# Reordered schedule for the mixing product, the feature product and the last group, with the first feature product issued before the block sums exist

A Trainium2 kernel in Tile, reviewed for correctness before it was run.

## The reference

~~~python
import numpy as np
import jax
import jax.numpy as jnp
def _softmax(x, axis=-1):
    return jax.nn.softmax(x, axis=axis)
def _gelu(x):
    return jax.nn.gelu(x, approximate=True)
def _silu(x):
    return jax.nn.silu(x)
def _sigmoid(x):
    return jax.nn.sigmoid(x)
def _layernorm(x, axis=-1, eps=1e-5):
    m = jnp.mean(x, axis=axis, keepdims=True)
    v = jnp.var(x, axis=axis, keepdims=True)
    return (x - m) / jnp.sqrt(v + eps)
def _scatter_add(tgt, idx, src, axis=0):
    return tgt.at[idx].add(src)
def _segment_sum(src, seg, n):
    return jax.ops.segment_sum(src, seg, n)
kernel_name = 'mk_adj_seq_d2_adj_512_3ed22e'
def setup_inputs(seed: int = 0):
    np.random.seed(seed)
    _w = jnp.asarray
    def _rec_inputs():
        import jax
        import jax.numpy as jnp
        _gk = jax.random.key(seed)
        x = 7.22e-05 + 1 * jax.random.normal(jax.random.fold_in(_gk, 1), (64, 256, 512), jnp.float32)
        _a = jax.random.bernoulli(jax.random.fold_in(_gk, 2), 0.03125, (64, 256, 256))
        _a = jnp.logical_or(_a, jnp.swapaxes(_a, -1, -2))
        _a = jnp.logical_or(_a, jnp.eye(256, dtype=bool))
        _af = _a.astype(jnp.float32)
        adj = _af
        return x, adj
    x, adj = _rec_inputs()
    def _L0_gnn_setup():
        import jax, jax.numpy as jnp
        import numpy as np
        BS, N, H = (8, 2048, 512)
        NEG_INF = -1000000000.0
        LEAKY_SLOPE = 0.01
        key = jax.random.key(seed)
        ks = jax.random.split(key, 8)
        feats = jax.random.normal(ks[0], (BS, N, H), dtype=jnp.float32)
        adj = jax.random.randint(ks[1], (BS, N, N), 0, 2).astype(jnp.float32)
        adj = jnp.maximum(adj, jnp.eye(N, dtype=jnp.float32)[None])
        s = 1.0 / np.sqrt(H)
        return {'feats': feats, 'adj_mat': adj, 'fc_w': jax.random.normal(ks[2], (H, H), dtype=jnp.float32) * s, 'fc_b': jax.random.normal(ks[3], (H,), dtype=jnp.float32) * s, 'q_w': jax.random.normal(ks[4], (1, H), dtype=jnp.float32) * s, 'q_b': jax.random.normal(ks[5], (1,), dtype=jnp.float32) * s, 'k_w': jax.random.normal(ks[6], (1, H), dtype=jnp.float32) * s, 'k_b': jax.random.normal(ks[7], (1,), dtype=jnp.float32) * s}
    _L0_gnn_all = _L0_gnn_setup()
    _L0_gnn_in = {k: v for k, v in _L0_gnn_all.items() if k in ('fc_w', 'fc_b', 'q_w', 'q_b', 'k_w', 'k_b', )}
    del _L0_gnn_all
    def _L1_gnn_setup():
        import jax, jax.numpy as jnp
        import numpy as np
        NUM_HEADS = 8
        EPS = 1e-09
        key = jax.random.key(seed)
        ks = jax.random.split(key, 8)
        B, N, D = (2, 2048, 512)
        s = 1.0 / np.sqrt(D)
        x = jax.random.normal(ks[0], (B, N, D), dtype=jnp.float32)
        adjacency = jax.random.uniform(ks[1], (B, N, N), dtype=jnp.float32)
        W_q = jax.random.normal(ks[2], (D, D), dtype=jnp.float32) * s
        W_k = jax.random.normal(ks[3], (D, D), dtype=jnp.float32) * s
        W_v = jax.random.normal(ks[4], (D, D), dtype=jnp.float32) * s
        b_q = jnp.zeros((D,), jnp.float32)
        b_k = jnp.zeros((D,), jnp.float32)
        b_v = jnp.zeros((D,), jnp.float32)
        w_g = jax.random.normal(ks[5], (2 * D,), dtype=jnp.float32) * (1.0 / np.sqrt(2 * D))
        b_g = jnp.zeros((), jnp.float32)
        return {'x': x, 'adjacency': adjacency, 'W_q': W_q, 'b_q': b_q, 'W_k': W_k, 'b_k': b_k, 'W_v': W_v, 'b_v': b_v, 'w_g': w_g, 'b_g': b_g}
    _L1_gnn_all = _L1_gnn_setup()
    _L1_gnn_in = {k: v for k, v in _L1_gnn_all.items() if k in ('W_q', 'b_q', 'W_k', 'b_k', 'W_v', 'b_v', 'w_g', 'b_g', )}
    del _L1_gnn_all
    return {
        "x": x,
        "adj": adj,
        "L0_gnn_fc_w": _L0_gnn_in["fc_w"],
        "L0_gnn_fc_b": _L0_gnn_in["fc_b"],
        "L0_gnn_q_w": _L0_gnn_in["q_w"],
        "L0_gnn_q_b": _L0_gnn_in["q_b"],
        "L0_gnn_k_w": _L0_gnn_in["k_w"],
        "L0_gnn_k_b": _L0_gnn_in["k_b"],
        "L1_gnn_W_q": _L1_gnn_in["W_q"],
        "L1_gnn_b_q": _L1_gnn_in["b_q"],
        "L1_gnn_W_k": _L1_gnn_in["W_k"],
        "L1_gnn_b_k": _L1_gnn_in["b_k"],
        "L1_gnn_W_v": _L1_gnn_in["W_v"],
        "L1_gnn_b_v": _L1_gnn_in["b_v"],
        "L1_gnn_w_g": _L1_gnn_in["w_g"],
        "L1_gnn_b_g": _L1_gnn_in["b_g"],
    }
def reference(x, adj, L0_gnn_fc_w, L0_gnn_fc_b, L0_gnn_q_w, L0_gnn_q_b, L0_gnn_k_w, L0_gnn_k_b, L1_gnn_W_q, L1_gnn_b_q, L1_gnn_W_k, L1_gnn_b_k, L1_gnn_W_v, L1_gnn_b_v, L1_gnn_w_g, L1_gnn_b_g):
    import jax
    import jax.numpy as jnp
    def _L0_gnn_ref(feats, adj_mat, fc_w, fc_b, q_w, q_b, k_w, k_b):
        import jax, jax.numpy as jnp
        import numpy as np
        BS, N, H = (8, 2048, 512)
        NEG_INF = -1000000000.0
        LEAKY_SLOPE = 0.01
        feat_proj = jnp.einsum('bnh,oh->bno', feats, fc_w) + fc_b
        q = jnp.einsum('bnh,oh->bno', feat_proj, q_w) + q_b
        k = jnp.einsum('bnh,oh->bno', feat_proj, k_w) + k_b
        logits = q + jnp.swapaxes(k, 2, 1)
        masked = logits + (1.0 - adj_mat) * NEG_INF
        masked = jnp.where(masked >= 0, masked, LEAKY_SLOPE * masked)
        atten = jax.nn.softmax(masked, axis=-1)
        out = jnp.einsum('bnm,bmh->bnh', atten, feat_proj)
        return out + feats
    def _L1_gnn_ref(x, adjacency, W_q, b_q, W_k, b_k, W_v, b_v, w_g, b_g):
        import jax, jax.numpy as jnp
        import numpy as np
        NUM_HEADS = 8
        EPS = 1e-09
        B, N, D = x.shape
        H = NUM_HEADS
        hd = D // H
        Q = (x @ W_q + b_q).reshape(B, N, H, hd)
        K = (x @ W_k + b_k).reshape(B, N, H, hd)
        V = (x @ W_v + b_v).reshape(B, N, H, hd)
        scores = jnp.einsum('bihd,bjhd->bhij', Q, K) / jnp.sqrt(jnp.float32(hd))
        a = x @ w_g[:D]
        c = x @ w_g[D:]
        soul_bias = a[:, :, None] + c[:, None, :] + b_g
        scores = scores + (soul_bias + jnp.log(adjacency + EPS))[:, None, :, :]
        attn = jax.nn.softmax(scores, axis=-1)
        out = jnp.einsum('bhij,bjhd->bihd', attn, V).reshape(B, N, D)
        return out + x
    x = _L0_gnn_ref(x, adj, L0_gnn_fc_w, L0_gnn_fc_b, L0_gnn_q_w, L0_gnn_q_b, L0_gnn_k_w, L0_gnn_k_b)
    x = _L1_gnn_ref(x, adj, L1_gnn_W_q, L1_gnn_b_q, L1_gnn_W_k, L1_gnn_b_k, L1_gnn_W_v, L1_gnn_b_v, L1_gnn_w_g, L1_gnn_b_g)
    return x
~~~

## The kernel before

This version gave wrong values:

~~~text
output 0 (64, 256, 512): relative error 4.918e-02 (under 2e-2 is asked for); farthest at (63, 181, 187): -2.315614938735962 for 1.313657522201538
~~~

Parts that the change does not touch are left out, as marked.

~~~python
from contextlib import ExitStack
import concourse.bass as bass
import concourse.tile as tile
from concourse import act_sets
from concourse import mybir
from concourse.bass import ts
from concourse.masks import make_identity
from concourse._compat import with_exitstack
F32 = mybir.dt.float32
I32 = mybir.dt.int32
AF = mybir.ActivationFunctionType
ALU = mybir.AluOpType
AX = mybir.AxisListType
ENGINES = {getattr(mybir.EngineType, e) for e in ("PE", "DVE", "Activation", "Pool", "SP")}
P = 128
LOWEST = -3.4028234663852886e38
R_LOW, R_HIGH = 1e-20, 1e25
@with_exitstack
def kernel_body(
    ctx: ExitStack,
    tc: tile.TileContext,
    x: bass.AP,
# ... lines 23 to 38 left out
):
    nc = tc.nc
    NB, N, D = x.shape
    NH = 8
    HD = D // NH
    B = 32
    RS = P // 4
    NC = D // P
    TPG = N // P
    GP = 2
    T = GP * TPG
    TOK = GP * N
    NG = NB // GP
    SCALE = 1.0 / HD**0.5
    HALF = D // 2
# ... lines 54 to 56 left out
    const = ctx.enter_context(tc.tile_pool(name="const", bufs=1))
# ... lines 58 to 63 left out
    ident = const.tile([P, P], F32, tag="ident", name="ident")
    make_identity(nc, ident)
    eps = const.tile([P, 1], F32, tag="eps", name="eps")
    nc.gpsimd.memset(eps, 1e-9)
    minus = const.tile([P, 1], F32, tag="minus", name="minus")
    nc.gpsimd.memset(minus, -1.0)
    def column(src, tag, pool=const, q=nc.sync):
        t = pool.tile([P, NC], F32, tag=tag, name=tag)
        q.dma_start(t, src.rearrange("(c p) -> p c", p=P))
        return t
    def row(src, tag, pool=const):
        n = src.shape[0]
        t = pool.tile([P, n], F32, tag=tag, name=tag)
        nc.sync.dma_start(t, src.unsqueeze(0).to_broadcast([P, n]))
        return t
    def weights(src, tag, pool):
        t = pool.tile([P, NC, D], F32, tag=tag, name=tag)
        nc.sync.dma_start(t, src.rearrange("(c p) d -> p c d", p=P))
        return t
    def transposed_weights(w, pool, take, copy):
        t = pool.tile([P, NC, D], F32, tag="fcT", name="fcT")
# ... lines 85 to 90 left out
    wk_row = const.tile([P, D], F32, tag="wk_row", name="wk_row")
    wq_row = const.tile([P, D], F32, tag="wq_row", name="wq_row")
    kqc = const.tile([P, 1], F32, tag="kqc", name="kqc")
    NR, NCHECK = 6, 3
    recip0 = const.tile([P, NG, T], F32, tag="recip0", name="recip0")
    recip1 = const.tile([P, NR, GP, NC, N // B], F32, tag="recip1", name="recip1")
    def fast():
        main = ExitStack()
        with main:
            one = main.enter_context(tc.tile_pool(name="one", bufs=1))
            wts = main.enter_context(tc.tile_pool(name="wts", bufs=1))
            two = main.enter_context(tc.tile_pool(name="two", bufs=2))
            four = main.enter_context(tc.tile_pool(name="four", bufs=4))
            eight = main.enter_context(tc.tile_pool(name="eight", bufs=8))
            ps = main.enter_context(
                tc.tile_pool(name="ps", bufs=8, space=bass.MemoryType.PSUM)
            )
            written = []
            def bank(name, whole=True):
                written.append(whole)
                return ps.tile([P, 512], F32, tag="bank", name=name)
# ... lines 112 to 114 left out
            dram = main.enter_context(
                tc.tile_pool(name="dram", bufs=2, space=bass.MemoryType.DRAM)
            )
            drams = main.enter_context(
                tc.tile_pool(name="drams", bufs=4, space=bass.MemoryType.DRAM)
            )
            def load_adj(g):
                a_sb = one.tile([P, TPG, GP * N // B, B], F32, tag="adj", name=f"adj_{g}")
# ... lines 123 to 128 left out
            def load_x(g):
                x_sb = one.tile([P, T, D], F32, tag="x", name=f"x_{g}")
                nc.sync.dma_start(x_sb, xf[ts(g, TOK), :].rearrange("(t p) d -> p t d", p=P))
                return x_sb
            ones = const.tile([P, 2, RS], F32, tag="ones", name="ones")
# ... lines 134 to 136 left out
            every = const.tile([P, P], F32, tag="every", name="every")
# ... lines 138 to 141 left out
            fc_nat = one.tile([P, T, D], F32, tag="xT", name="fc_nat")
            for c in range(NC):
                nc.scalar.dma_start(fc_nat[:, c, :], fc_w[ts(c, P), :])
            def rows_of_chunks(vectors, name, tag):
                t = one.tile([NC * len(vectors), P], F32, tag=tag, name=name)
# ... lines 147 to 155 left out
            cols_0 = const.tile([P, 3 * NC], F32, tag="cols_0", name="cols_0")
            cols_1 = const.tile([P, 2 * NC], F32, tag="cols_1", name="cols_1")
# ... lines 158 to 168 left out
            def rows_of_x():
# ... lines 170 to 175 left out
                rows = one.tile([2, D], F32, tag="junk", name="rows_qk_sb")
# ... lines 177 to 186 left out
            def constant():
                both = two.tile([P, NC], F32, tag="c", name="qk_col")
                part = two.tile([P, 2, T], F32, tag="part", name="qk_fcb")
# ... lines 190 to 200 left out
            def constants_of_projections():
# ... lines 202 to 210 left out
                rows = two.tile([P, HALF], F32, tag="xt", name="pc_rows")
# ... lines 212 to 221 left out
                return add
            def block(w, r, c):
                return w[:, 2 * r : 2 * r + 2, c * HALF : (c + 1) * HALF]
            def blocks_of_weights(w, name):
                a11, a12, a21, a22 = (block(w, f, o) for o, f in ((0, 0), (0, 1), (1, 0), (1, 1)))
                s = wts.tile([P, 3, 2, HALF], F32, tag=f"{name}_s", name=f"{name}_s")
# ... lines 228 to 238 left out
            def blocks_of_tokens(xT, name):
# ... lines 240 to 242 left out
                s = one.tile([P, 4, 2, N], F32, tag="tb", name=name)
# ... lines 244 to 248 left out
            def blocks_of_x1(xp, name):
# ... lines 250 to 256 left out
                s = one.tile([P, 4, TPG * HALF], F32, tag="tb", name=name)
# ... lines 258 to 260 left out
                xc = one.tile([P, 3, TPG * HALF], F32, tag="xT", name=f"{name}_c")
                def issue(n):
                    nc.vector.tensor_tensor(t[n], *sums[n], ALU.subtract)
                def copy(n):
                    nc.scalar.copy(place(xc[:, n]), (given[0], given[2], given[3])[n])
                def moving(b):
# ... lines 267 to 272 left out
            class Product:
# ... lines 274 to 309 left out
                def keep(self, src, o, n):
                    s = four.tile([P, 2, HALF], F32, tag="s", name=f"{self.name}_s{n}")
                    self.read(s, src, o)
                    return s
                def sum(self, o, k, src, s):
                    dst = self.out(o, k)
                    nc.vector.tensor_tensor(dst, self.like(src, dst), self.like(s, dst), ALU.add)
                def p1(self):
                    self.r = self.fresh(1)
                def keep_1(self):
                    if not self.onto:
                        self.s1 = self.keep(self.r, 0, 1)
                        return
                    self.r1 = whole_bank(f"{self.name}_2").rearrange("p (m k) -> p m k", m=2)
                    nc.scalar.copy(self.r1, self.r)
                def p2(self):
                    if self.onto:
                        self.add(2, self.r1, False)
                    else:
                        self.r1 = self.fresh(2)
                def sum_00(self):
                    if self.onto:
                        self.read(self.out(0, 0), self.r1, 0)
                    else:
                        self.sum(0, 0, self.r1, self.s1)
                def p6(self):
                    self.add(6, self.r, False)
                    self.s2 = self.keep(self.r, 1, 2)
                def p7(self):
                    self.r2 = self.fresh(7)
                def p5(self):
                    self.add(5, self.r, False)
                    self.s4 = self.keep(self.r, 1, 4)
                def sum_11(self):
                    self.sum(1, 1, self.r2, self.s4)
                def p3(self):
                    self.add(3, self.r, False)
                    self.read(self.out(0, 1), self.r, 0)
                def p4(self):
                    self.add(4, self.r2, False)
                def sum_10(self):
                    self.sum(1, 0, self.r2, self.s2)
            class Mixed(Product):
                def __init__(self, name, a, b, out, r):
                    super().__init__(name, a, b, out, True)
                    self.recip = r
                def keep(self, src, o, n):
                    k = n // 4
                    s = four.tile([P, 2, HALF], F32, tag="s", name=f"{self.name}_s{n}")
                    for m in range(2):
                        nc.scalar.mul(s[:, m], src[:, m], self.recip[:, TPG * m + k : TPG * m + k + 1])
                    if n == 4:
                        nc.gpsimd.tensor_tensor(self.out(0, k), s, self.out(0, k), ALU.add)
                    nc.gpsimd.tensor_tensor(s, s, self.out(o, k), ALU.add)
                    return s
                def sum(self, o, k, src, s):
                    dst = self.out(o, k)
                    for m in range(2):
                        nc.vector.scalar_tensor_tensor(
                            dst[:, m], src[:, m], self.recip[:, TPG * m + k : TPG * m + k + 1],
                            s[:, m], ALU.mult, ALU.add,
                        )
                def keep_1(self):
                    self.r1 = whole_bank(f"{self.name}_2").rearrange("p (m k) -> p m k", m=2)
                    nc.scalar.copy(self.r1, self.r)
                def p2(self):
                    self.add(2, self.r1, False)
                def sum_00(self):
                    self.sum(0, 0, self.r1, self.out(0, 0))
                def p3(self):
                    self.r3 = self.fresh(3)
                def sum_01(self):
                    self.sum(0, 1, self.r3, self.out(0, 1))
            class Mix:
# ... lines 384 to 397 left out
                def keep(self, src, n):
                    s = four.tile([P, GP, 2, N // 2], F32, tag="s", name=f"{self.name}_s{n}")
                    nc.scalar.copy(s, src)
                    return s
                def sum(self, o, k, src, s):
                    nc.vector.tensor_tensor(self.out(o, k), src, s, ALU.add)
                def p1(self):
                    self.r = self.fresh(1)
                def keep_1(self):
                    self.s1 = self.keep(self.r, 1)
                def p7(self):
                    self.r2 = self.fresh(7)
                def keep_7(self):
                    self.s7 = self.keep(self.r2, 7)
                def p6(self):
                    self.add(6, self.r, False)
                def keep_2(self):
                    self.s2 = self.keep(self.r, 2)
                def p2(self):
                    self.r1 = self.fresh(2)
                def sum_00(self):
                    self.sum(0, 0, self.r1, self.s1)
                def p5(self):
                    self.add(5, self.r, False)
                def sum_11(self):
                    self.sum(1, 1, self.r, self.s7)
                def p4(self):
                    self.add(4, self.r2, False)
                def sum_10(self):
                    self.sum(1, 0, self.r2, self.s2)
                def p3(self):
                    self.add(3, self.r, False)
                def read_3(self):
                    nc.scalar.copy(self.out(0, 1), self.r)
            def dot_rows(src, w_row, init, dst, name):
                junk = one.tile([P, D], F32, tag="junk", name=name)
# ... lines 434 to 437 left out
            v_all = one.tile([P, T, D], F32, tag="v", name="v")
            q_cols = const.tile([P, B], F32, tag="q_cols", name="q_cols")
            nc.gpsimd.memset(q_cols, 0.0)
            ALL = 2 * NC * N // B + TOK // B
            class Group:
                older = None
                def __init__(self, g):
                    self.g = g
                    self.k = two.tile([P, T], F32, tag="k", name=f"k_{g}")
                    self.q = q_cols
                def load_adj(self):
                    self.a = load_adj(self.g)
                def load_x(self):
                    self.x = load_x(self.g)
                def dot_k(self, t):
                    dot_rows(
                        self.x[:, t, :], wk_row, kqc if self.g == 0 else 0.0,
                        self.k[:, t : t + 1], f"jk_{self.g}_{t}",
                    )
                def dot_q(self, t):
                    dot_rows(
                        self.x[:, t, :], wq_row, 0.0, self.q[:, t : t + 1], f"jq_{self.g}_{t}"
                    )
                def adjt(self, mask=False):
                    g = self.g
                    self.am = two.tile([P, TPG, GP, N], F32, tag="am", name=f"am_{g}")
                    self.e0 = one.tile([P, TPG, GP, N], F32, tag="e0", name=f"e0_{g}")
                    flat = "p j g i -> p (j g i)"
                    am, e0 = self.am.rearrange(flat), self.e0.rearrange(flat)
                    nc.vector.transpose(am, self.a.rearrange("p j b c -> p (j b c)"))
                    if mask:
                        nc.vector.tensor_scalar(e0, am, 1.0, 1e9, ALU.subtract, ALU.mult)
                def mask(self):
                    flat = "p j g i -> p (j g i)"
                    am, e0 = self.am.rearrange(flat), self.e0.rearrange(flat)
                    nc.scalar.activation(e0, am, AF.Identity, bias=minus)
                    nc.scalar.activation(e0, e0, AF.Identity, bias=kqc, scale=1e9)
                def add_eps(self):
                    am = self.am.rearrange("p j g i -> p (j g i)")
                    nc.scalar.activation(am, am, AF.Identity, bias=eps)
                def queries(self):
# ... lines 479 to 484 left out
                    self.qrow = one.tile([P, TOK], F32, tag="qrow", name=f"qrow_{self.g}")
                    nc.scalar.copy(self.qrow, pt)
                def turn_q(self):
                    self.qt = two.tile([P, B], F32, tag="qt", name=f"qt_{self.g}")
                    nc.vector.transpose(self.qt, self.q)
                def spread(self):
                    q = dram.tile([B, P // B, B], F32, tag="q", name=f"q_{self.g}")
                    nc.sync.dma_start(q.rearrange("t a r -> a t r"), self.qt)
                    self.qrow = one.tile([P, TOK], F32, tag="qrow", name=f"qrow_{self.g}")
# ... lines 494 to 497 left out
                def weights(self, jc):
                    for gr in range(GP):
                        self.logits(jc, gr)
                    self.leaky(jc)
                def logits(self, jc, gr):
                    t = gr * TPG + jc
                    eg = self.e0[:, jc, gr]
                    nc.vector.scalar_tensor_tensor(
                        eg, self.qrow[:, ts(gr, N)], self.k[:, t : t + 1], eg, ALU.add, ALU.add
                    )
                def leaky(self, jc):
                    e = self.e0[:, jc].rearrange("p g i -> p (g i)")
                    nc.vector.scalar_tensor_tensor(e, e, 0.01, e, ALU.mult, ALU.max)
                    nc.scalar.activation(e, e, AF.Exp)
                def turn_0(self):
                    self.es0t = two.tile([P, TOK], F32, tag="xt", name=f"es0t_{self.g}")
                    if self.older is None:
                        self.parts_all = two.tile(
# ... lines 516 to 519 left out
                    nc.vector.transpose(self.es0t, self.es0)
                def part_0(self):
                    nc.vector.tensor_reduce(
                        self.parts_all[:, ALL - TOK // B : ALL],
                        self.es0t.rearrange("p (m c) -> p m c", c=B), AX.X, ALU.add,
                    )
                def recip(self):
# ... lines 527 to 536 left out
                    tot = one.tile([P, T], F32, tag="tot0", name=f"tot0_{self.g}")
                    for q in range(P // B):
                        rows = slice(q * B, (q + 1) * B)
                        nc.scalar.copy(
                            tot[rows, :], pt[rows, :].rearrange("p (t q) -> p q t", q=P // B)[:, q]
                        )
                    nc.vector.reciprocal(recip0[:, self.g, :], tot)
                def sums(self):
# ... lines 545 to 552 left out
                    self.sms = one.tile([P, P], F32, tag="oTs", name=f"sms_{self.g}")
                    nc.scalar.copy(self.sms, sm)
                def recip_of_sums(self):
                    pt = bank(f"rc_{self.g}", False)[:, 0:P]
# ... lines 557 to 560 left out
                def begin_mix(self):
                    g, half = self.g, N // 2
                    self.yT = one.tile([P, NC, TOK], F32, tag="xT", name=f"yT_{g}")
                    self.xs = one.tile([P, 4, GP, HALF], F32, tag="tb", name=f"xs_{g}")
                    self.et = one.tile([P, 3, GP, half], F32, tag="oTs", name=f"et_{g}")
                    self.es0 = two.tile([P, TOK], F32, tag="xt", name=f"es0_{g}")
# ... lines 567 to 590 left out
                    b = {1: self.eb11, 2: self.eb21, 3: self.eb22, 4: et[:, 2], 5: et[:, 0],
                         6: et[:, 1], 7: es0[:, 1]}
                    yT = self.yT.rearrange("p (f m) (g k n) -> p f k g m n", f=2, g=GP, n=half)
                    self.y = Mix(f"y_{g}", a, b, lambda o, k: yT[:, o, k])
                def sum_x(self, n):
                    dst, l, r, op = self.sums_x[n]
                    nc.gpsimd.tensor_tensor(dst, l, r, op)
                def sum_e(self, n):
                    dst, l, r, op = self.sums_e[n]
                    nc.vector.tensor_tensor(dst, l, r, op)
                def begin_features(self):
                    g = self.g
                    def of_tokens(src):
                        return lambda o, k: tiles_of_half(src, k)[
                            :, :, o * HALF : (o + 1) * HALF
                        ]
                    b, self.ysum = blocks_of_tokens(self.yT, f"tb_{g}")
                    self.pf = Mixed(f"pf_{g}", "fc", b, of_tokens(self.x), recip0[:, g, :])
                def features_first(self):
                    g = self.g
                    xT = one.tile([P, NC, TOK], F32, tag="qT", name=f"xT_{g}")
                    fp = v_all
                    for t in range(T):
                        pt = bank(f"xTp_{g}_{t}", False)
                        for c in range(NC):
                            nc.tensor.transpose(pt[:, ts(c, P)], self.x[:, t, ts(c, P)], ident)
                        nc.vector.tensor_copy(
                            xT[:, :, ts(t, P)], pt.rearrange("p (c n) -> p c n", c=NC)
                        )
                        if t == 0:
                            spread_rows(rows_qk)
                    fcT = transposed_weights(fc_nat, wts, lambda name: bank(name, False), nc.scalar.copy)
                    for t in range(T):
                        self.dot_q(t)
                    def product(t):
                        pp = bank(f"fp_{g}_{t}")
                        for c in range(NC):
# ... lines 628 to 630 left out
                            )
                        nc.scalar.copy(fp[:, t, :], pp)
                    product(0)
                    self.queries()
                    k_constant()
                    for t in range(T):
                        self.dot_k(t)
                    self.adjt(True)
                    product(1)
                    self.weights(0)
                    self.weights(1)
                    self.add_eps()
                    product(2)
                    add_constants = constants_of_projections()
# ... lines 645 to 651 left out
                    self.recip_of_sums()
                    self.begin()
                    sums = blocks_of_weights(wv_sb, "v") + blocks_of_weights(fcT, "fc")
                    for t in range(T):
# ... lines 656 to 671 left out
                def begin(self):
# ... lines 673 to 679 left out
                    self.x1T = one.tile([P, 2, GP, TPG * HALF], F32, tag="x1T", name=f"x1T_{g}")
                    self.c = two.tile([P, T], F32, tag="c", name=f"c_{g}")
                    self.qT = one.tile([P, NC, TOK], F32, tag="qT", name=f"qT_{g}")
                    self.kT = one.tile([P, NC, TOK], F32, tag="kT", name=f"kT_{g}")
                    self.v = v_all
                    b, c, self.xsum, self.copy = blocks_of_x1(self.x1T, f"t1b_{g}")
                    self.pv = Product(f"pv_{g}", "v", c, to_v, True, onto=g > 0)
                    self.pq = Product(f"pq_{g}", "q", b, to(self.qT), False, bq_col, onto=g > 0)
                    self.pk = Product(f"pk_{g}", "k", b, to(self.kT), False, onto=g > 0)
                def turn_x(self, o, k):
                    x1 = tiles_of_half(self.x, k)[:, :, o * HALF : (o + 1) * HALF]
                    xt = two.tile([P, TPG * HALF], F32, tag="xt", name=f"xt_{self.g}_{o}{k}")
# ... lines 692 to 695 left out
                def put(self, o, k):
                    d = drams.tile([P, TPG * HALF], F32, tag="x1", name=f"xd_{self.g}_{o}{k}")
                    nc.sync.dma_start(d, self.xt)
                    self.d[o, k] = d
                def fetch(self, o, k):
                    src = self.d[o, k].rearrange("(a r) (q n) -> q r a n", r=B, q=P // B)
                    dst = self.x1T[:, o, k].rearrange("(q r) (a n) -> q r a n", r=B, a=P // B)
                    for q in range(P // B):
                        nc.sync.dma_start(dst[q], src[q])
                def x1t(self, t):
# ... lines 706 to 708 left out
                    for f in range(2):
                        x1T = self.x1T[:, f, t % TPG].rearrange(
                            "p (a t c m) -> p t c a m", a=P // B, t=TPG, m=B
                        )
                        nc.scalar.copy(
                            x1T[:, t // TPG],
                            pt[:, ts(f, HALF)].rearrange("p (c a m) -> p c a m", c=2, m=B),
                        )
                def keys(self, t):
                    dot_rows(
                        self.x[:, t, :], wgc_row, 0.0, self.c[:, t : t + 1], f"jc_{self.g}_{t}"
                    )
                def residual(self, gr):
                    tag = ("oTs", "adj")[gr]
                    self.xv = one.tile([P, NC, N], F32, tag=tag, name=f"xv_{self.g}_{gr}")
# ... lines 724 to 732 left out
                def turn_residual(self, gr):
# ... lines 734 to 736 left out
                    self.xb[gr] = pool.tile([P, NC * N], F32, tag=tag, name=f"xb_{self.g}_{gr}")
                    nc.vector.transpose(self.xb[gr], self.xv.rearrange("p c i -> p (c i)"))
                def scores(self, u):
                    g, (gr, hg) = self.g, divmod(u, 2)
                    for jc in range(TPG):
# ... lines 742 to 758 left out
                def exp(self, u, jc):
                    t = u // 2 * TPG + jc
                    e = eight.tile([P, 2, 2, N], F32, tag="e", name=f"e_{self.g}_{u}_{jc}")
# ... lines 762 to 766 left out
                    self.e[u, jc] = e
                def factor(self, u, jc):
                    ef = self.e[u, jc].rearrange("p a b i -> p (a b) i")
                    nc.vector.tensor_tensor(
# ... lines 771 to 773 left out
                def both(self, u):
                    self.esum[u] = one.tile([P, 2, 2, N], F32, tag="es", name=f"es_{self.g}_{u}")
# ... lines 776 to 778 left out
                def attend(self, gr):
# ... lines 780 to 782 left out
                    self.oTs[gr] = one.tile([P, 2, 512], F32, tag=tag, name=f"oTs_{g}_{gr}")
                    for hg in range(2):
                        po = bank(f"oT_{g}_{gr}_{hg}")
                        oT = po.rearrange("p (r i) -> p r i", r=2)
                        for pr in range(2):
                            for jc in range(TPG):
                                for par in range(2):
# ... lines 790 to 797 left out
                                    )
                        nc.scalar.copy(self.oTs[gr][:, hg, :], po)
                def est(self, u):
                    g, (gr, hg), nb = self.g, divmod(u, 2), NC * N // B
                    if hg == 0:
                        self.part_all = two.tile([P, ALL], F32, tag="part", name=f"part_{g}_{gr}")
                        self.part = self.part_all[:, 0 : 2 * nb].rearrange("p (a m) -> p a m", a=2)
                    tag = "adj" if u == 3 else "e0"
                    self.turned = one.tile([P, NC * N], F32, tag=tag, name=f"est_{g}_{u}")
                    nc.vector.transpose(self.turned, self.esum[u].rearrange("p a b i -> p (a b i)"))
                def part_of(self, u):
                    nc.vector.tensor_reduce(
                        self.part[:, u % 2, :], self.turned.rearrange("p (m c) -> p m c", c=B),
                        AX.X, ALU.add,
                    )
                def totals_0(self):
                    half = NC * N // B // 2
                    self.tot = bank(f"tot_{self.g}_0", False)[:, 0 : 2 * half]
                    for par in range(2):
# ... lines 817 to 820 left out
                        )
                def ratios_0(self):
                    self.rs = recip1[:, (self.g + 1) % NR, 0]
                    nc.vector.reciprocal(self.rs.rearrange("p m b -> p (m b)"), self.tot)
                def totals(self, gr):
                    nb = NC * N // B
                    self.all_sums = bank(f"tot_{self.g}_{gr}", False)[:, 0 : 2 * nb]
# ... lines 828 to 830 left out
                    )
                def ratios(self, gr):
                    self.rs = recip1[:, (self.g + 1) % NR, gr]
                    sums = self.all_sums.rearrange("p (a b m) -> p b a m", a=2, b=2)
# ... lines 835 to 839 left out
                def sums_of_e(self, gr):
# ... lines 841 to 851 left out
                    self.sms1[gr] = two.tile([P, N], F32, tag="xt", name=f"sms1_{g}_{gr}")
                    nc.scalar.copy(self.sms1[gr], sm)
                def turn(self, gr):
                    g = self.g
                    self.osb[gr] = one.tile([P, NC * N], F32, tag="osb", name=f"osb_{g}_{gr}")
                    nc.vector.transpose(self.osb[gr], self.oTs[gr].rearrange("p a i -> p (a i)"))
                def ratios_r(self, gr):
                    g, nb = self.g, N // B
                    rc = two.tile([P, 2, nb], F32, tag="rc", name=f"rc_{g}_{gr}")
# ... lines 861 to 868 left out
                    self.rs = recip1[:, (g + 1) % NR, gr]
                def divide(self, gr):
                    nb, rs = N // B, self.rs
                    blocks = self.osb[gr].rearrange("p (m c) -> p m c", c=B)
# ... lines 873 to 877 left out
                    )
                def complete(self, gr):
                    nc.vector.tensor_tensor(self.xb[gr], self.osb[gr], self.xb[gr], ALU.add)
                    self.osb[gr] = self.xb[gr]
                def ratios_t(self, gr):
                    self.st = one.tile([P, N], F32, tag="es", name=f"st_{self.g}_{gr}")
                    nc.vector.transpose(self.st, self.sms1[gr])
                def finish(self, gr, hg):
                    g, nb = self.g, N // B
                    if hg == 0:
                        self.osb[gr] = one.tile(
# ... lines 889 to 898 left out
                    if hg == 1:
                        self.store(gr, gr == 0)
                def store(self, gr, last=False):
                    queues = 2 * (nc.sync, nc.scalar) if last else 4 * (nc.sync,)
                    dst = of[ts(self.g * GP + gr, N), :].rearrange(
# ... lines 904 to 908 left out
            def in_range(lo, hi, name):
                n0, n1 = (hi - lo) * T, (hi - lo) * GP * NC * N // B
                ok = one.tile([P, n0 + n1], F32, tag="junk", name=f"ok_{name}")
# ... lines 912 to 918 left out
                okp = const.tile([P, 1], F32, tag=f"okp_{name}", name=f"okp_{name}")
                nc.vector.tensor_reduce(okp, ok, AX.X, ALU.min)
                if "all" in checked:
                    nc.vector.tensor_tensor(okp, okp, checked["all"], ALU.min)
                checked["all"] = okp
            FIRST = """
                F.features_first
                F.pq.p1 F.pq.keep_1 F.copy:0 F.pk.p1 F.pk.keep_1 F.pv.p1 F.pv.keep_1 F.keys:2 F.keys:3
                F.xsum:0 F.keys:0 F.xsum:1 F.keys:1 X.load_x X.load_adj F.xsum:2 F.pq.p6
                F.pq.p7 F.pq.p2 F.pq.sum_00 F.xsum:3 X.dot_q:0 X.dot_q:1
                F.pq.p5 F.pk.p6 F.pq.sum_11 F.pq.p3 X.dot_q:2 X.dot_q:3 X.turn_q X.spread
                F.pq.p4 F.pq.sum_10 F.copy:1 F.copy:2 X.adjt X.dot_k:0 X.dot_k:1
                F.pk.p7 F.pk.p5 F.pk.sum_11 F.residual:0 X.dot_k:2 F.pk.p2 F.pk.sum_00 X.dot_k:3
                F.turn_residual:0 F.pk.p3 F.pk.p4 F.pk.sum_10 X.mask X.add_eps
                F.pv.p6 F.pv.p7 X.logits:0:0 X.logits:0:1 X.logits:1:0 X.leaky:0 X.logits:1:1
                F.pv.p5 F.pv.p2 F.pv.sum_11 X.leaky:1 F.pv.p3 F.pv.p4 F.pv.sum_00 F.pv.sum_10
            """
            STEP = """
                F.begin_mix F.sum_x:0 F.sum_e:3 F.sum_e:4 F.sum_e:0 F.turn_0 F.sum_x:1 F.sum_e:1 F.part_0 F.sum_x:2 F.sum_e:2 F.sum_x:3 A.scores:0 A.exp:0:0 A.exp:0:1 A.factor:0:0 A.factor:0:1 A.both:0 A.scores:1 A.exp:1:0 A.exp:1:1 A.factor:1:1 A.scores:2 A.exp:2:0 A.exp:2:1 A.scores:3 A.exp:3:0 A.exp:3:1 F.y.p1 F.y.keep_1 F.y.p7 F.y.keep_7 F.y.p6 F.y.keep_2 F.y.p2 F.y.sum_00 F.y.p5 F.y.sum_11 F.y.p4 F.y.sum_10 F.recip D.ratios:1 D.divide:1 F.y.p3 F.y.read_3 F.begin_features F.ysum:0 F.ysum:1 F.pf.p1 F.pf.keep_1 F.ysum:2 F.pf.p3 F.ysum:3 F.pf.p2 F.pf.sum_00 F.pf.p6 F.pf.p7 F.pf.p5 F.pf.sum_11 F.pf.sum_01 F.begin F.turn_x:0:0 F.put:0:0 F.turn_x:1:1 F.fetch:0:0 F.put:1:1 F.turn_x:0:1 A.factor:1:0 A.factor:2:0 A.factor:2:1 A.factor:3:1 A.factor:3:0 A.est:0 A.both:1 A.part_of:0 A.residual:1 A.attend:0 A.est:1 D.complete:1 A.part_of:1 A.turn:0 F.put:0:1 A.attend:1 F.copy:0 F.fetch:0:1 A.totals_0 A.ratios_0 F.pf.p4 F.fetch:1:1 F.pf.sum_10 F.pq.p1 F.turn_x:1:0 F.put:1:0 F.fetch:1:0 A.both:2 F.xsum:0 F.pq.keep_1 F.keys:2 F.pk.p1 F.pk.keep_1 F.xsum:1 F.xsum:2 F.keys:3 A.est:2 D.store:1 F.keys:0 A.divide:0 F.pv.p1 F.keys:1 F.pv.keep_1 F.pq.p6 F.pq.p7 F.pq.p2 A.complete:0 X.load_x F.pq.sum_00 A.part_of:2 F.pq.p5 F.pq.sum_11 F.pk.p6 F.copy:2 F.xsum:3 A.turn_residual:1 F.pq.p3 F.pq.p4 A.both:3 X.load_adj X.dot_q:0 X.dot_q:1 F.pq.sum_10 X.dot_q:2 F.copy:1 X.dot_q:3 X.turn_q A.turn:1 X.dot_k:0 F.pk.p7 F.pk.p5 F.pk.sum_11 X.dot_k:1 X.adjt F.pk.p2 X.mask F.pk.p3 F.pk.p4 X.spread X.dot_k:2 X.dot_k:3 check F.pv.p6 A.est:3 F.pk.sum_00 F.pv.p7 X.logits:1:1 F.pv.p5 F.residual:0 F.pv.p2 F.pk.sum_10 A.part_of:3 X.add_eps X.logits:0:0 X.logits:0:1 F.pv.sum_11 F.pv.p3 X.leaky:0 X.logits:1:0 X.leaky:1 F.pv.sum_00 A.store:0 F.turn_residual:0 F.pv.p4 F.pv.sum_10
            """
            LAST = """
                F.pk.sum_00 F.pk.sum_10 F.residual:0 A.store:0 F.turn_residual:0 A.est:3
                A.part_of:3 F.pv.p6 F.scores:2 F.exp:2:0 F.exp:2:1 F.scores:3 F.exp:3:0 F.exp:3:1 F.scores:0 F.exp:0:0 F.exp:0:1 F.scores:1 F.exp:1:0 F.exp:1:1 F.pv.p7
                A.totals:1 F.pv.p5 F.pv.p3 F.residual:1 F.factor:2:0 F.factor:2:1
                F.factor:3:0 F.factor:3:1 F.factor:0:0 F.factor:0:1 F.factor:1:0 F.pv.sum_11
                A.ratios:1 F.factor:1:1 A.divide:1 A.complete:1 A.store:1 F.turn_residual:1
                F.sums_of_e:1 F.sums_of_e:0 F.attend:1 F.ratios_t:1 F.ratios_r:1
                F.ratios_t:0 F.ratios_r:0 F.pv.p2 check_ranges F.pv.sum_00 F.pv.p4
                turn_checked F.finish:1:0 F.pv.sum_10 F.finish:1:1 F.attend:0 flag_ready
                F.finish:0:0 F.finish:0:1
            """
            def check_ranges():
                in_range(NG - NCHECK, NG, "last")
            def turn_checked():
                checked["row"] = bank("pok", False)[0:1, 0:P]
                nc.tensor.transpose(checked["row"], checked["all"], ident)
            def flag_ready():
                oks = one.tile([1, 2], F32, tag="oks", name="oks")
                nc.vector.tensor_reduce(oks[:, 0:1], checked["row"], AX.X, ALU.min)
                nc.vector.tensor_copy(flag, oks[:, 0:1])
            checked = {}
            def step(d, a, f, n, own):
                f.older = d
                groups = {"D": d, "A": a, "F": f, "X": n}
                pieces = (FIRST if a is None else STEP).split()
                if n is None:
                    pieces = pieces[: pieces.index("F.pk.p4") + 1] + LAST.split()
                for piece in pieces:
                    if piece in own:
# ... lines 968 to 977 left out
            with tc.manual_schedule(engines=ENGINES):
# ... lines 979 to 987 left out
                for g in range(NG):
                    n = Group(g + 1) if g + 1 < NG else None
                    def check():
                        if d is not None and d.g % NCHECK == 1:
                            in_range(max(d.g + 1 - NCHECK, 0), d.g + 1, f"{d.g}")
                    own = {
                        "check": check, "check_ranges": check_ranges, "turn_checked": turn_checked,
                        "flag_ready": flag_ready,
                    }
                    step(d, a, f, n, own)
                    d, a, f = a, f, n
    def general(pool):
# ... lines 1000 to 1009 left out
        with tc.tile_pool(name="gwps", bufs=2, space=bass.MemoryType.PSUM) as wps:
            fcT = transposed_weights(
                fc_nat, pool, lambda name: wps.tile([P, 512], F32, tag="bank", name=name),
                nc.vector.tensor_copy,
            )
        with tc.For_i(0, NG, 1) as g, ExitStack() as stack:
            one = stack.enter_context(tc.tile_pool(name="gone", bufs=1))
            ps = stack.enter_context(
                tc.tile_pool(name="gps", bufs=4, space=bass.MemoryType.PSUM)
            )
            def bank(name):
                return ps.tile([P, 512], F32, tag="gbank", name=name)
            def tile_of(shape, name):
                return one.tile([P, *shape], F32, tag=name, name=name)
# ... lines 1024 to 1072 left out
            for t in range(T):
                pf = bank(f"gpf{t}")
                product(pf, lambda c: xT[:, c, ts(t, P)], lambda c: fcT[:, c, :])
                nc.vector.tensor_tensor(fpg[:, t, :], pf, w["fcb_row"], ALU.add)
                e = e0[:, t, :]
                nc.vector.scalar_tensor_tensor(
# ... lines 1079 to 1159 left out
    flag = const.tile([1, 1], I32, tag="flag", name="flag")
# ... lines 1161 to 1163 left out
    with tc.If(fine == 0):
        with tc.tile_pool(name="gw", bufs=1) as pool:
            general(pool)
_INS = [
# ... lines 1168 to 1172 left out
_OUTS = [((64, 256, 512), "float32")]
def kernel(**inputs):
# ... lines 1175 to 1181 left out
    for name in _INS:
# ... lines 1183 to 1186 left out
        args.append(nc.dram_tensor(f"in_{name}_dram", a.shape, _mybir.dt.from_np(a.dtype), kind="ExternalInput").ap())
    for i, (shape, dtype) in enumerate(_OUTS):
        dt = _mybir.dt.from_np(_np.dtype(dtype))
        args.append(nc.dram_tensor(f"out_{i}_dram", shape, dt, kind="ExternalOutput").ap())
# ... lines 1191 to 1196 left out
~~~

## The change

The change lets the feature projection overlap the tail of the neighbour-mixing product. `pf.p1` needs only one block of `yT`, so it is issued before `y.p3` and `y.p4`. The sums of token blocks move to a new piece, `begin_sums`, which runs once the `tb` slot is free. The last group's schedule now finishes all four blocks of V before `attend:1` reads them.

~~~diff
--- before.py
+++ after.py
@@ -603,10 +603,12 @@
                     def of_tokens(src):
                         return lambda o, k: tiles_of_half(src, k)[
                             :, :, o * HALF : (o + 1) * HALF
                         ]
-                    b, self.ysum = blocks_of_tokens(self.yT, f"tb_{g}")
+                    b = {1: block(self.yT, 0, 0)}
                     self.pf = Mixed(f"pf_{g}", "fc", b, of_tokens(self.x), recip0[:, g, :])
+                def begin_sums(self):
+                    self.pf.b, self.ysum = blocks_of_tokens(self.yT, f"tb_{self.g}")
                 def features_first(self):
                     g = self.g
                     xT = one.tile([P, NC, TOK], F32, tag="qT", name=f"xT_{g}")
                     fp = v_all
@@ -933,20 +935,45 @@
                 F.pv.p6 F.pv.p7 X.logits:0:0 X.logits:0:1 X.logits:1:0 X.leaky:0 X.logits:1:1
                 F.pv.p5 F.pv.p2 F.pv.sum_11 X.leaky:1 F.pv.p3 F.pv.p4 F.pv.sum_00 F.pv.sum_10
             """
             STEP = """
-                F.begin_mix F.sum_x:0 F.sum_e:3 F.sum_e:4 F.sum_e:0 F.turn_0 F.sum_x:1 F.sum_e:1 F.part_0 F.sum_x:2 F.sum_e:2 F.sum_x:3 A.scores:0 A.exp:0:0 A.exp:0:1 A.factor:0:0 A.factor:0:1 A.both:0 A.scores:1 A.exp:1:0 A.exp:1:1 A.factor:1:1 A.scores:2 A.exp:2:0 A.exp:2:1 A.scores:3 A.exp:3:0 A.exp:3:1 F.y.p1 F.y.keep_1 F.y.p7 F.y.keep_7 F.y.p6 F.y.keep_2 F.y.p2 F.y.sum_00 F.y.p5 F.y.sum_11 F.y.p4 F.y.sum_10 F.recip D.ratios:1 D.divide:1 F.y.p3 F.y.read_3 F.begin_features F.ysum:0 F.ysum:1 F.pf.p1 F.pf.keep_1 F.ysum:2 F.pf.p3 F.ysum:3 F.pf.p2 F.pf.sum_00 F.pf.p6 F.pf.p7 F.pf.p5 F.pf.sum_11 F.pf.sum_01 F.begin F.turn_x:0:0 F.put:0:0 F.turn_x:1:1 F.fetch:0:0 F.put:1:1 F.turn_x:0:1 A.factor:1:0 A.factor:2:0 A.factor:2:1 A.factor:3:1 A.factor:3:0 A.est:0 A.both:1 A.part_of:0 A.residual:1 A.attend:0 A.est:1 D.complete:1 A.part_of:1 A.turn:0 F.put:0:1 A.attend:1 F.copy:0 F.fetch:0:1 A.totals_0 A.ratios_0 F.pf.p4 F.fetch:1:1 F.pf.sum_10 F.pq.p1 F.turn_x:1:0 F.put:1:0 F.fetch:1:0 A.both:2 F.xsum:0 F.pq.keep_1 F.keys:2 F.pk.p1 F.pk.keep_1 F.xsum:1 F.xsum:2 F.keys:3 A.est:2 D.store:1 F.keys:0 A.divide:0 F.pv.p1 F.keys:1 F.pv.keep_1 F.pq.p6 F.pq.p7 F.pq.p2 A.complete:0 X.load_x F.pq.sum_00 A.part_of:2 F.pq.p5 F.pq.sum_11 F.pk.p6 F.copy:2 F.xsum:3 A.turn_residual:1 F.pq.p3 F.pq.p4 A.both:3 X.load_adj X.dot_q:0 X.dot_q:1 F.pq.sum_10 X.dot_q:2 F.copy:1 X.dot_q:3 X.turn_q A.turn:1 X.dot_k:0 F.pk.p7 F.pk.p5 F.pk.sum_11 X.dot_k:1 X.adjt F.pk.p2 X.mask F.pk.p3 F.pk.p4 X.spread X.dot_k:2 X.dot_k:3 check F.pv.p6 A.est:3 F.pk.sum_00 F.pv.p7 X.logits:1:1 F.pv.p5 F.residual:0 F.pv.p2 F.pk.sum_10 A.part_of:3 X.add_eps X.logits:0:0 X.logits:0:1 F.pv.sum_11 F.pv.p3 X.leaky:0 X.logits:1:0 X.leaky:1 F.pv.sum_00 A.store:0 F.turn_residual:0 F.pv.p4 F.pv.sum_10
+                F.begin_mix F.sum_x:0 F.sum_e:3 F.sum_e:4 F.sum_e:0 F.turn_0 F.sum_x:1
+                F.sum_e:1 F.part_0 F.sum_x:2 F.sum_e:2 F.sum_x:3 A.scores:0 A.exp:0:0
+                A.exp:0:1 A.factor:0:0 A.factor:0:1 A.both:0 A.scores:1 A.exp:1:0 A.exp:1:1
+                A.factor:1:1 A.scores:2 A.exp:2:0 A.exp:2:1 A.scores:3 A.exp:3:0 A.exp:3:1
+                F.y.p1 F.y.keep_1 F.y.p2 F.y.sum_00 F.y.p6 F.y.keep_2 F.y.p7 F.y.keep_7
+                F.y.p5 F.y.sum_11 F.recip D.ratios:1 F.begin_features F.pf.p1 F.pf.keep_1
+                F.y.p3 F.y.read_3 F.y.p4 F.y.sum_10 F.begin_sums F.ysum:0 F.ysum:1 F.pf.p3
+                F.ysum:2 F.ysum:3 F.pf.p6 F.pf.p2 F.pf.sum_00 F.pf.p5 F.pf.sum_01 F.pf.p7
+                F.pf.sum_11 D.divide:1 F.begin F.turn_x:0:0 F.put:0:0 F.turn_x:1:1
+                F.fetch:0:0 F.put:1:1 F.turn_x:0:1 A.factor:1:0 A.factor:2:0 A.factor:2:1
+                A.factor:3:1 A.factor:3:0 A.est:0 A.both:1 A.part_of:0 A.residual:1
+                A.attend:0 A.est:1 D.complete:1 A.part_of:1 A.turn:0 F.put:0:1 A.attend:1
+                F.copy:0 F.fetch:0:1 A.totals_0 A.ratios_0 F.pf.p4 F.fetch:1:1 F.pf.sum_10
+                F.pq.p1 F.turn_x:1:0 F.put:1:0 F.fetch:1:0 A.both:2 F.xsum:0 F.pq.keep_1
+                F.keys:2 F.pk.p1 F.pk.keep_1 F.xsum:1 F.xsum:2 F.keys:3 A.est:2 D.store:1
+                F.keys:0 A.divide:0 F.pv.p1 F.keys:1 F.pv.keep_1 F.pq.p6 F.pq.p7 F.pq.p2
+                A.complete:0 X.load_x F.pq.sum_00 A.part_of:2 F.pq.p5 F.pq.sum_11 F.pk.p6
+                F.copy:2 F.xsum:3 A.turn_residual:1 F.pq.p3 F.pq.p4 A.both:3 X.load_adj
+                X.dot_q:0 X.dot_q:1 F.pq.sum_10 X.dot_q:2 F.copy:1 X.dot_q:3 X.turn_q
+                A.turn:1 X.dot_k:0 F.pk.p7 F.pk.p5 F.pk.sum_11 X.dot_k:1 X.adjt F.pk.p2
+                X.mask F.pk.p3 F.pk.p4 X.spread X.dot_k:2 X.dot_k:3 check F.pv.p6 A.est:3
+                F.pk.sum_00 F.pv.p7 X.logits:1:1 F.pv.p5 F.residual:0 F.pv.p2 F.pk.sum_10
+                A.part_of:3 X.add_eps X.logits:0:0 X.logits:0:1 F.pv.sum_11 F.pv.p3
+                X.leaky:0 X.logits:1:0 X.leaky:1 F.pv.sum_00 A.store:0 F.turn_residual:0
+                F.pv.p4 F.pv.sum_10
             """
             LAST = """
                 F.pk.sum_00 F.pk.sum_10 F.residual:0 A.store:0 F.turn_residual:0 A.est:3
-                A.part_of:3 F.pv.p6 F.scores:2 F.exp:2:0 F.exp:2:1 F.scores:3 F.exp:3:0 F.exp:3:1 F.scores:0 F.exp:0:0 F.exp:0:1 F.scores:1 F.exp:1:0 F.exp:1:1 F.pv.p7
-                A.totals:1 F.pv.p5 F.pv.p3 F.residual:1 F.factor:2:0 F.factor:2:1
-                F.factor:3:0 F.factor:3:1 F.factor:0:0 F.factor:0:1 F.factor:1:0 F.pv.sum_11
-                A.ratios:1 F.factor:1:1 A.divide:1 A.complete:1 A.store:1 F.turn_residual:1
-                F.sums_of_e:1 F.sums_of_e:0 F.attend:1 F.ratios_t:1 F.ratios_r:1
-                F.ratios_t:0 F.ratios_r:0 F.pv.p2 check_ranges F.pv.sum_00 F.pv.p4
-                turn_checked F.finish:1:0 F.pv.sum_10 F.finish:1:1 F.attend:0 flag_ready
-                F.finish:0:0 F.finish:0:1
+                A.part_of:3 F.pv.p6 F.scores:2 F.exp:2:0 F.exp:2:1 F.scores:3 F.exp:3:0
+                F.exp:3:1 F.scores:0 F.exp:0:0 F.exp:0:1 F.scores:1 F.exp:1:0 F.exp:1:1
+                F.pv.p7 A.totals:1 F.pv.p5 F.pv.p3 F.residual:1 F.factor:2:0 F.factor:2:1
+                F.factor:3:0 F.factor:3:1 F.factor:0:0 F.pv.sum_11 F.pv.p2 F.factor:0:1
+                F.pv.p4 F.factor:1:0 F.pv.sum_00 A.ratios:1 F.factor:1:1 F.pv.sum_10
+                F.sums_of_e:1 F.sums_of_e:0 A.divide:1 A.complete:1 A.store:1
+                F.turn_residual:1 F.attend:1 F.ratios_t:1 F.ratios_r:1 F.ratios_t:0
+                F.ratios_r:0 check_ranges turn_checked F.finish:1:0 F.finish:1:1 F.attend:0
+                flag_ready F.finish:0:0 F.finish:0:1
             """
             def check_ranges():
                 in_range(NG - NCHECK, NG, "last")
             def turn_checked():
~~~

## The check

The check is the build for the chip, then a run in the instruction-level simulator with its race detector on. The run must end, and the outputs must be finite and agree with the reference within bounds. The ways it can end:

A. it passes
B. a data race: two accesses to the same memory (SBUF, PSUM or DRAM) that nothing orders, a PSUM bank conflict among them
C. a semaphore race: a wait that different increments can meet, or an increment or clear that is not ordered with a wait and can change what the wait sees
D. deadlock or hang: instructions wait on each other for ever, whether the build finds the cycle, the simulator stops, or the run times out
E. NaN or inf turns up in an output or on the way
F. wrong values: finite, but they differ from the reference by more than the check allows
G. a read of memory that was never written or still holds another tile's data, or an access out of bounds
H. the build refuses the kernel: no space, an operand or instruction that the hardware rules do not allow, or a check of the builder such as low-precision accumulation
I. the chip stops the program with an error

## The review, before the run

**The last group.** Token halves go by tile parity: `x1t` places tile t in `self.x1T[:, f, t % TPG]`, and `Mixed` scales with `self.recip[:, TPG * m + k]`. Each half therefore holds one tile of each graph. The old `LAST` ran `F.attend:1` before `F.pv.sum_00` and `F.pv.sum_10`, so half the keys of graph 63 came from the previous group's `v_all`. That fits an error farthest at index 63 and of about 5e-2 overall. The new `LAST` has all four V results before `F.attend:1`. This repair looks right.

**Algebra of the new order.**
- y: `keep_1` precedes p6, `keep_2` precedes p5, `keep_7` precedes p4, and `sum_11` precedes p3. Safe.
- pf: `keep_1` copies r before p6; p6 keeps s2 before p5. `sum_01` follows the p5 update of `out(0, 1)`, and `sum_11` reads r2 before p4. Safe.
- By the numbering in `Mix`, P3 takes a plain block (B22), so p3 before `ysum:2` is fine. p6, p5, p7 and p4 follow all four sums.
- `F.recip` still precedes `D.ratios:1` and every scaled read. Safe.

**Slots.**
- `tb`: `xs` is last read by y.p3, and `begin_sums` comes after it. Safe.
- `s`, four buffers: the order is y.s1, y.s2, y.s7, pf.s2, pf.s4. pf.s4 can take y.s1's slot, freed at `y.sum_00`. Safe.
- PSUM: the bank sequence is still three for y, one for `recip`, then pf p1, `keep_1`, p3, p7. The `whole` flags keep their positions. The Trainium skill's PSUM page says an engine write sets no written bit, so the seed in `keep_1` relies on the previous tenant; that reliance is unchanged by count.
- y.r and y.r2 are released before `attend:0` asks for banks. No wait cycle found.

**The block that pf.p1 reads.** This deserves the least trust. The new operand is `b = {1: block(self.yT, 0, 0)}`. `block` returns `w[:, 2 * r : 2 * r + 2, c * HALF : (c + 1) * HALF]`, which here is `yT[:, 0:2, 0:256]`.

The mixing product writes through `self.yT.rearrange("p (f m) (g k n) -> p f k g m n", f=2, g=GP, n=half)` with half = 128. The column is g·256 + k·128 + n. So `out(0, 0)` covers chunks 0–1, columns 0–127 and 256–383. `out(0, 1)` covers chunks 0–1, columns 128–255 and 384–511.

Before `F.pf.p1` the schedule has run only `F.y.sum_00` and `F.y.sum_11`. The latter fills chunks 2–3. Columns 128–255 of chunks 0–1 are written by `read_3` (`nc.scalar.copy(self.out(0, 1), self.r)`), which now comes after `F.pf.keep_1`. Dependency tracking cannot help: in program order the read comes first, so `read_3` merely waits for it.

`yT` uses tag `xT` with one buffer. Its earlier tenant is the previous group's `xc`, [P, 3, 512], which covers those same bytes. The stationary loads for the second token tile therefore read bytes still belonging to `xc`. This happens at the first `STEP`, for group 1.

The block is also the wrong set of tokens. Parity half 0 is tiles 0 and 2, while a contiguous 256 columns are tiles 0 and 1, all of graph 0. Even with full data, graph 1's first tile would receive tokens of graph 0. The old path worked for most groups, so `blocks_of_tokens` presumably uses a strided view. If `Product` expects that view's extra dimension, the build could stop on a shape instead.

**Remaining doubts.** The bodies of `Product` and `blocks_of_tokens` are not shown. No slice taken from the 256 contiguous columns gives two 128-token tiles without touching columns 128–255. Semaphores are generated, and nothing manual changed there. Numerics are the same products in a new order.

Chances: A 13%, B 2%, C 1%, D 4%, E 3%, F 13%, G 50%, H 13%, I 1%.
Forecast: G.

## The result

The version read memory that it had not written, or went out of bounds.

~~~text
RuntimeError: Attempt to read data for sbuf tensor yT_1_605 (id: 92) accessed memory that's potentially conflicting with
  - t1b_0_c_357 (line 261, id: 59)
~~~

## The repair

A later version passed the same check. Against the failing version:

~~~diff
--- before.py
+++ after.py
@@ -598,19 +598,19 @@
                 def sum_e(self, n):
                     dst, l, r, op = self.sums_e[n]
                     nc.vector.tensor_tensor(dst, l, r, op)
                 def begin_features(self):
                     g = self.g
                     def of_tokens(src):
                         return lambda o, k: tiles_of_half(src, k)[
                             :, :, o * HALF : (o + 1) * HALF
                         ]
-                    b = {1: block(self.yT, 0, 0)}
+                    b = {1: halves(self.yT)[:, 0, 0]}
                     self.pf = Mixed(f"pf_{g}", "fc", b, of_tokens(self.x), recip0[:, g, :])
                 def begin_sums(self):
                     self.pf.b, self.ysum = blocks_of_tokens(self.yT, f"tb_{self.g}")
                 def features_first(self):
                     g = self.g
                     xT = one.tile([P, NC, TOK], F32, tag="qT", name=f"xT_{g}")
                     fp = v_all
                     for t in range(T):
                         pt = bank(f"xTp_{g}_{t}", False)
~~~

## Why

**The fault.** `begin_features` gives the first feature product its operand through `b = {1: block(self.yT, 0, 0)}`. `block` returns `w[:, 2 * r : 2 * r + 2, c * HALF : (c + 1) * HALF]`. With `HALF = D // 2` = 256 this is `yT[:, 0:2, 0:256]`: feature chunks 0 and 1, columns 0–255.

The mixing product fills `yT` through `"p (f m) (g k n) -> p f k g m n"` with n = 128. A column is g·256 + k·128 + n. So `out(0, 0)` covers chunks 0–1 at columns 0–127 and 256–383, while `out(0, 1)` covers columns 128–255 and 384–511. The contiguous slice takes half of each.

**Order of events.** In the new `STEP`, `F.y.sum_00` and `F.y.sum_11` come before `F.pf.p1`. The first writes `out(0, 0)`. The second writes `out(1, 1)`, in chunks 2–3. Columns 128–255 of chunks 0–1 are written by `nc.scalar.copy(self.out(0, 1), self.r)` in `read_3`. `F.y.p3 F.y.read_3` stands after `F.pf.p1 F.pf.keep_1`, so `pf.p1` asks for those columns before any instruction of this `yT` has written them.

The bytes have an earlier owner. `yT` has tag `"xT"` in the pool `one`, which has one buffer. So does `xc`, named `f"{name}_c"` and of shape `[P, 3, TPG * HALF]`, that is 1536 floats. Chunks 0–1 of `yT` are floats 0–1023, inside that range. The first group runs `FIRST`, and its `begin` makes `t1b_0_c`. The next group is the first to run `STEP`, and its `begin_mix` makes `yT_1`. The message names this pair: a read of `yT_1_605` meets `t1b_0_c_357`.

Nothing refused the shape. `yT` is `[P, NC, TOK]` with `TOK` = 512, the same as the `[P, NC, D]` weights that `block` is also applied to.

**The slice also names the wrong tokens.** Token half 0 is tiles 0 and 2, one from each graph. `Mixed` shows it in `self.recip[:, TPG * m + k : TPG * m + k + 1]`. Columns 0–255 are tiles 0 and 1, both of the first graph.

**The repair.** Its only line is `b = {1: halves(self.yT)[:, 0, 0]}`. The body of `halves` is not printed. The view that fits the passing run is the half of tokens and features that `out(0, 0)` writes, which `sum_00` completes before `pf.p1`. That would cure both faults: every byte read is written, and the tokens are the right ones.

The order of `STEP` stays as in the failing version, so issuing `pf.p1` before `y.p3` was sound and only the view was wrong. Moving `F.pf.p1` behind `F.y.read_3` and `F.y.sum_10` would have silenced this read but kept the wrong tokens (not run).

The line-wrapping of the schedules, `begin_sums` and the new `LAST` have nothing to do with this message.

**Not settled.** The message gives no byte range. The earlier wrong values fit the old `LAST`, where `F.attend:1` preceded `F.pv.sum_00` and `F.pv.sum_10`. The later version passes with the new `LAST`, but no run changes `LAST` alone.

## On a chip

Yes, by the code. Nothing shown says that a chip tracks which tile owns a byte, so the read would take the old contents of `xc` as mixed features of the first graph's second tile, where the first tile of the other graph belongs. That product stays in `self.r` and reaches all four output blocks of `pf`, so the fast path's result would be wrong and most likely finite (not run).

## The review in hindsight

The review forecast G and named the line, the missing writer and the earlier tenant. The deciding step was to expand the write view of `yT` into column numbers and compare it with the slice that `block` returns. It then asked which pieces had run before `F.pf.p1`. Listing the writers gave `sum_00` and `sum_11` only, with `read_3` placed later.

It also saw that the contiguous 256 columns are the wrong tokens whatever the order. The one-line repair, with the schedule unchanged, agrees with that.

The review kept 13% for a refused shape, because the bodies of `Product` and `blocks_of_tokens` are left out. That was a fair reserve, and no refusal came. No real flaw shows in the argument.

## What to carry to other kernels

When a consumer is moved ahead of part of its producer, write out the exact index ranges of the consumer's view and of each producer piece that has already run. A helper written for one tensor can fit another by shape and still cut it across the grouping in which it is filled. A read placed before its write in program order gets no protection from dependency tracking, so on a reused slot it can meet the earlier tile's bytes. Check too that the view names the right elements, since a later position in the schedule would not mend that.
